# A change to a kernel

A Trainium2 kernel in raw Bass. Each change is traced through the code before it is run; then its result is given, and at the end why.

## The inputs

From the reference program:

~~~python
kernel_name = 'mk_adaln_attn_ffn_d1_seqx_r4_6fad38'
~~~

The reference program's inputs, by name, type and shape:

~~~text
x: float32 [64, 64, 512]
itok_B_0_7: int32 [64]
fside_8xS_0: float32 [8, 64]
itok_B_0_6: int32 [64]
L0_cond_weights: float32 [8, 64, 64]
L0_attn_WA: float32 [512, 256]
L0_attn_bA: float32 [256]
L0_attn_WB: float32 [256, 64]
L0_attn_bB: float32 [64]
L0_attn_WC: float32 [256, 1024]
L0_attn_bC: float32 [1024]
L0_attn_WUQ: float32 [128, 2048]
L0_attn_WUK: float32 [128, 2048]
L0_attn_WUV: float32 [128, 2048]
L0_attn_WZ: float32 [2048, 512]
L0_attn_bZ: float32 [512]
L0_cond2_W: float32 [512, 512]
L0_cond2_A: float32 [8, 16, 512]
L0_cond2_Bm: float32 [8, 512, 16]
L0_cond2_scalings: float32 [8]
L0_ffn_Wg: float32 [512, 4]
L0_ffn_bg: float32 [4]
L0_ffn_W1: float32 [4, 512, 2048]
L0_ffn_W2: float32 [4, 2048, 512]
~~~

## The kernel

This version passes the check below. Parts that the changes do not touch are left out, as marked.

~~~python
from contextlib import ExitStack
import numpy as np
import concourse.bass as bass
from concourse import mybir
F32 = mybir.dt.float32
F32R = mybir.dt.float32r
BF16 = mybir.dt.bfloat16
I32 = mybir.dt.int32
U32 = mybir.dt.uint32
ALU = mybir.AluOpType
ACT = mybir.ActivationFunctionType
AX = mybir.AxisListType.X
P = 128
B, C, T = 64, 64, 512
NSUB, NADAPT, RANK = 8, 8, 16
NH, DH, DR, L = 16, 128, 64, 128
SCALE = float(np.float32((DH + DR) ** -0.5))
MASKED = -1.0e30
TC = T // P
GB = 8
NG = B // GB
GT = GB * C
NPAIR = GT // P
NU = NH // 2
NTOK = B * C
NT = NTOK // P
NE, HID = 4, 2048
CAP = NTOK // NE
NCH = CAP // P
HC = HID // P
BITS = 3
TRIALS = 30 // BITS
# ... lines 33 to 39 stand in the diff
    def rope(feature, size):
        theta = np.exp(-(feature // 2).astype(np.float32) / np.float32(size)
                       * np.log(np.float32(10000.0))).astype(np.float32)
        angle = (np.arange(1, C + 1, dtype=np.float32)[None] * theta[:, None]).astype(np.float32)
        sign = np.where(feature % 2 == 0, -1.0, 1.0).astype(np.float32)[:, None]
        return np.cos(angle), np.sin(angle) * sign
    p = np.arange(P)
    pairs = [rope(u * P + p, DR * NH) for u in range(NU)]
    cosk, sink = rope(p % DR, DR)
# ... lines 49 to 57 stand in the diff
        "trial": np.broadcast_to(trial.view(np.float32), (P, CANDS * TRIALS)),
    }
def const_table(name):
    columns = const_columns()
    return np.concatenate([columns[n] for n in TABLES[name]], 1).astype(np.float32)
def split_product(nc, out, pairs, start=True, stop=True):
    last = None
    for n, ((ah, al), (bh, bl)) in enumerate(pairs):
        nc.tensor.matmul(out, ah, bh, start=start and n == 0, stop=False)
        nc.tensor.matmul(out, ah, bl, start=False, stop=False)
        last = nc.tensor.matmul(out, al, bh, start=False, stop=stop and n == len(pairs) - 1)
    return last
def spread_weights(nc, K, dve, g, batches):
    for j in batches:
        h, n = j % 2, j // 2
        rows = slice(h * C, (h + 1) * C)
        s = dve.value_load(K["subj"][0:1, bass.ds(g * GB + j, 1)], min_val=0, max_val=NSUB - 1)
        nc.vector.tensor_copy(K["wblk"][rows, n, rows], K["wsub"][rows, bass.ds(s, 1), :].squeeze(1)
                              ).then_inc(K.sems["wblk_ready"], 1)
def absorb_weights(nc, K, A, W):
    HG = NH // 4
    with ExitStack() as ctx:
        def sb(name, shape, dt=F32):
            return ctx.enter_context(nc.sbuf_tensor(name, shape, dt))
        def bank(name):
            return ctx.enter_context(nc.psum_tensor(name, [P, 512], F32))
        def sem(name):
            return ctx.enter_context(nc.semaphore(name))
# ... lines 86 to 89 left out
        wc = sb("wc_raw", [P, 2, DR * NH])
        wb = sb("wb_raw", [P, 2, DR])
        upT = {n: sb(f"upT_{n}", [P, 2, 512]) for n in "qkv"}
        bank_t = {n: bank(f"w_t{n}") for n in "qkv"}
        bank_a = bank("w_a")
        bank_m = [bank(f"w_m{i}") for i in range(4)]
# ... lines 96 to 107 left out
        block = ctx.enter_context(nc.Block())
        wz_d = A["WZ"].rearrange("(h d) n -> d h n", d=DH)
        @block.sync
        def _(sp):
            sp.dma_start(K["always"][:, :], A["always"]).then_inc(consts_in, 16)
            def up_chunk(i):
                cols = slice(i * 4 * DH, (i + 1) * 4 * DH)
# ... lines 115 to 133 left out
        def _(act):
            with nc.allow_non_contiguous_dma(reason="a few small vectors, once"):
                act.dma_start(K["subj"][:, :], A["subj"].partition_broadcast(NSUB)).then_inc(small_in, 16)
                for h in range(2):
                    act.dma_start(K["bB"][h * DR:(h + 1) * DR, :],
                                  A["bB"].rearrange("(p o) -> p o", o=1)).then_inc(small_in, 16)
                    act.dma_start(K["wsub"][h * C:(h + 1) * C, :, :],
# ... lines 141 to 146 left out
                act.dma_start(K["attend"][:, :], A["attend"]).then_inc(small_in, 16)
# ... lines 148 to 168 left out
            nc.scalar.copy(W["WBh"][:, :, :, :],
                           wb[:, :, :].unsqueeze(2).to_broadcast([P, 2, 2, DR])).then_inc(s_hi, 1)
        @block.gpsimd
        def _(pool):
# ... lines 173 to 180 left out
            nc.gpsimd.tensor_tensor(W["WBl"][:, :, :, :],
                                    wb[:, :, :].unsqueeze(2).to_broadcast([P, 2, 2, DR]),
                                    W["WBh"][:, :, :, :].bitcast(F32), ALU.subtract).then_inc(s_lo, 1)
        @block.vector
        def _(dve):
# ... lines 186 to 191 left out
            for i in range(HG):
# ... lines 193 to 203 left out
                if i == 1:
                    dve.wait_ge(small_in, SMALL)
                    nc.vector.tensor_scalar(K["sel"][:, :], K["subj"][:, :], K.parts["part"][0:NSUB, :], None,
                                            ALU.is_equal).then_inc(zeroed, 1)
                    dve.wait_ge(zeroed, 2)
                if i in (1, 2):
                    spread_weights(nc, K, dve, 0, range((i - 1) * GB // 2, i * GB // 2))
            dve.wait_ge(sum_mm, 1)
            nc.vector.tensor_copy(K["colsum"][:, :], bank_t["k"][:, 0:4].rearrange("p (i two) -> p i two", two=2)[:, :, 0])
        @block.tensor
        def _(pe):
            def transposes(i):
                for n in "qkv":
# ... lines 217 to 221 left out
                    for j in range(4):
                        h = 4 * i + j
                        last = nc.tensor.transpose(bank_t[n][:, j * P:(j + 1) * P], up[n][:, h * P:(h + 1) * P],
                                                   K.parts["ident"])
# ... lines 226 to 228 left out
            for i in range(HG):
# ... lines 230 to 236 left out
                for j in range(4):
                    cols = slice(j * P, (j + 1) * P)
# ... lines 239 to 250 left out
            for i in range(2):
                for c in range(TC):
                    last = nc.tensor.matmul(bank_t["k"][:, 2 * i:2 * i + 2], wa[:, c, i * L:(i + 1) * L],
                                            K.parts["ones"][:, 0:2], start=c == 0, stop=c == TC - 1)
            last.then_inc(sum_mm, 1)
def lora_tiles(K):
    return (K["wblk"][:, :, :].rearrange("p n d -> p (n d)"),
            K["wsub"][:, :, :].rearrange("p n d -> p (n d)").rearrange("p (c n r) -> p c n r", c=TC, n=NADAPT))
HB = NH // 2
UB = NU // 2
STEPS = 2 * NPAIR
def attention(nc, K, A, W, out):
    with ExitStack() as ctx:
        def sb(name, shape, dt=F32):
            return ctx.enter_context(nc.sbuf_tensor(name, shape, dt))
        def bank(name):
            return ctx.enter_context(nc.psum_tensor(name, [P, 512], F32))
        def sem(name):
# ... lines 269 to 275 stand in the diff
        cond_h = nc.alloc_sbuf_tensor_at("cond_h", [P, TC, GT], F32R, offset=region)
        cond_l = nc.alloc_sbuf_tensor_at("cond_l", [P, TC, GT], F32R, offset=region + half_region)
        kv32, q32 = sb("kv32", [P, GT + C]), sb("q32", [P, GT])
        lat32 = (kv32[:, 0:GT], q32[:, :])
        lat_h, lat_l = sb("lat_h", [P, 2, GT], F32R), sb("lat_l", [P, 2, GT], F32R)
        kv_tok = sb("kv_tok", [P, GB, L])
        q_rope = sb("q_rope", [P, UB, GT])
        raw, swapped = sb("rope_raw", [P, GT]), sb("rope_swapped", [P, GT])
        lat_bias = (raw, swapped)
        bias_sel = swapped[0:NSUB, :].rearrange("n (b d) -> n b d", b=GB)
        score = sb("score", [P, HB, C])
        prob = sb("prob", [P, 2, HB, C])
        rmax, rsum, rinv = sb("rmax", [P, HB]), sb("rsum", [P, HB]), sb("rinv", [P, HB])
        wait_here = sb("wait_here", [1, 1])
        probT = sb("probT", [P, UB, P])
# ... lines 291 to 297 stand in the diff
            kvt_mm kvt_ev keys_mm qr_mm raw_ev swap_ev cos_ev sin_ev rope_done ka_mm ka_ev s_mm score_ev max_ev sub_ev
            exp_ev sum_ev inv_ev prob_ev pt_mm pt_ev mix0_mm mix1_mm mix0_hi mix1_hi mix0_lo mix1_lo wz_mm x2_ev""".split()
        S = {n: sem("at_" + n) for n in names}
        S.update((n, K.sems[n]) for n in ("x_in", "wblk_ready"))
        xres_in = K.xres_in
        x2_out = K.x2_out
        block = ctx.enter_context(nc.Block())
        x_d = A["x"].rearrange("(g n j) c t -> g (j c) n t", n=NPAIR, j=2)
        out_d = out.rearrange("(g n j) c t -> g (j c) n t", n=NPAIR, j=2)
        NR = NU + 1
        def over_groups(eng, first, body):
            first()
# ... lines 310 to 313 left out
        def _(sp):
            def first():
                pass
            def body(g, more):
# ... lines 318 to 330 left out
                for t in range(NPAIR):
                    sp.wait_ge(S["x2_ev"], g * STEPS + NPAIR + t + 1)
# ... lines 333 to 335 left out
                        sp.dma_start(x_res[:, t - 1, :], x_d[g + 1, :, t - 1, :]).then_inc(xres_in[t - 1], 16)
                if more:
                    sp.wait_ge(x2_out[1], g * 32 + 32)
                    sp.dma_start(x_res[:, NPAIR - 1, :], x_d[g + 1, :, NPAIR - 1, :]).then_inc(xres_in[NPAIR - 1], 16)
            over_groups(sp, first, body)
        @block.gpsimd
        def _(pool):
            def bias_rows(g):
                pool.wait_ge(S["rope_done"], g * NR)
                nc.gpsimd.tensor_tensor(bias_sel[:, :, :],
                                        K["sel"][:, bass.ds(g * GB, GB)].unsqueeze(2).to_broadcast([NSUB, GB, C]),
                                        K["fside"][:, :].unsqueeze(1).to_broadcast([NSUB, GB, C]),
# ... lines 348 to 357 stand in the diff
                nc.gpsimd.tensor_tensor(q_rope[:, u % UB, :].rearrange("p (b t) -> p b t", b=GB),
                                        raw[:, :].rearrange("p (b t) -> p b t", b=GB),
                                        cos.unsqueeze(1).to_broadcast([P, GB, C]), ALU.mult).then_inc(S["cos_ev"], 1)
            def gated(g, i):
                pool.wait_ge(S["inv_ev"], g * STEPS + i + 1)
                nc.gpsimd.tensor_tensor(prob[:, i % 2, :, :], prob[:, i % 2, :, :],
                                        rinv[:, :].unsqueeze(2).to_broadcast([P, HB, C]),
                                        ALU.mult).then_inc(S["prob_ev"], 1)
            def residual_bias(g, t):
                pool.wait_ge(xres_in[t], g * 16 + 16)
                nc.gpsimd.tensor_tensor(x_res[:, t, :], x_res[:, t, :], K["bZ"][:, :],
                                        ALU.add).then_inc(S["xres_biased"], 1)
            def project_front(g):
                keys_cos(g)
                for u in range(UB):
                    q_cos(g, u)
            def first():
# ... lines 375 to 399 left out
            over_groups(pool, first, body)
        @block.scalar
        def _(act):
            def latent_bias(g):
                act.wait_ge(S["bias_mm"], g + 1)
                for i in range(2):
                    nc.scalar.activation(lat_bias[i][:, :], bank_p[0][:, :], ACT.Identity, bias=K["bA"][:, i:i + 1],
                                         scale=K["colsum"][:, i:i + 1]).then_inc(S["lb_ev"], 1)
# ... lines 408 to 417 left out
            def keys_raw(g):
                act.wait_ge(S["lat_ev"], g * 2 + 2)
                act.wait_ge(S["keys_mm"], g + 1)
                nc.scalar.activation(raw[:, :], bank_p[1][:, :], ACT.Identity, bias=K["bB"][:, 0:1]
                                     ).then_inc(S["raw_ev"], 1)
            def q_raw(g, u):
                act.wait_ge(S["qr_mm"], g * NU + u + 1)
                act.wait_ge(S["swap_ev"], g * NR + u + 1)
                act.wait_ge(S["cos_ev"], g * NR + u + 1)
                nc.scalar.activation(raw[:, :], bank_p[u % 2][:, :], ACT.Identity, bias=K["bC"][:, u:u + 1]
                                     ).then_inc(S["raw_ev"], 1)
            def keys_absorbed(g, h):
                act.wait_ge(S["ka_mm"], g * NH + h + 1)
# ... lines 431 to 437 stand in the diff
                               ).then_inc(S["pt_ev"], 1)
            def mix_hi(g, i):
                for h in range(2):
                    act.wait_ge(S[("mix0_mm", "mix1_mm")[h]], g * STEPS + i + 1)
                    nc.scalar.copy(mix_h[:, i % 2, h, :, :], bank_m[h][:, :].rearrange("p (u q) -> p u q", u=UB)
                                   ).then_inc(S[("mix0_hi", "mix1_hi")[h]], 1)
            def first():
                latent_bias(0)
                for c in range(TC):
                    cond_hi(0, c)
                latent_hi(0, 0)
                latent_hi(0, 1)
                keys_raw(0)
                for u in range(UB):
                    q_raw(0, u)
                for h in range(HB):
# ... lines 454 to 458 left out
            def body(g, more):
# ... lines 460 to 465 left out
                for u in range(UB, NU):
# ... lines 467 to 495 left out
                if more:
                    keys_raw(g + 1)
                    for u in range(UB):
                        q_raw(g + 1, u)
                    for h in range(HB):
# ... lines 501 to 509 left out
            over_groups(act, first, body)
        @block.vector
        def _(dve):
# ... lines 513 to 516 left out
            def latent(g, i):
                dve.wait_ge(S["lb_ev"], g * 2 + 2)
                dve.wait_ge(S["lat_mm"], g * 2 + i + 1)
                nc.vector.tensor_tensor(lat32[i], bank_p[1 - i][:, :], lat_bias[i][:, :],
                                        ALU.add).then_inc(S["lat_ev"], 1)
            def wrap_keys(g):
                nc.vector.tensor_tensor(kv32[:, GT:GT + C], bank_p[1][:, 0:C], lat_bias[0][:, 0:C],
                                        ALU.add).then_inc(S["wrap_ev"], 1)
# ... lines 525 to 528 left out
            def turn(r, sin):
                dve.wait_ge(S["raw_ev"], r + 1)
                dve.wait_ge(S["rope_done"], r)
                nc.vector.memset(wait_here[:, :], 0.0)
                nc.vector.stream_shuffle(swapped[:, :], raw[:, :], [i ^ 1 for i in range(32)]
                                         ).then_inc(S["swap_ev"], 1)
                dve.wait_ge(S["swap_ev"], r + 1)
                v = swapped[:, :].rearrange("p (b t) -> p b t", b=GB)
                nc.vector.tensor_tensor(v, v, sin.unsqueeze(1).to_broadcast([P, GB, C]), ALU.mult
                                        ).then_inc(S["sin_ev"], 1)
                dve.wait_ge(S["sin_ev"], r + 1)
            def keys_rope(g):
                r = g * NR
# ... lines 542 to 552 stand in the diff
                dve.wait_ge(S["cos_ev"], r + 1)
                nc.vector.tensor_tensor(q_rope[:, u % UB, :], q_rope[:, u % UB, :], swapped[:, :], ALU.add
                                        ).then_inc(S["rope_done"], 1)
            def mix_lo(g, i):
                for h in range(2):
                    dve.wait_ge(S[("mix0_hi", "mix1_hi")[h]], g * STEPS + i + 1)
                    nc.vector.tensor_tensor(mix_l[:, i % 2, h, :, :], bank_m[h][:, :].rearrange("p (u q) -> p u q", u=UB),
                                            mix_h[:, i % 2, h, :, :].bitcast(F32), ALU.subtract
                                            ).then_inc(S[("mix0_lo", "mix1_lo")[h]], 1)
            def per_head(row):
                return row[:, :].unsqueeze(2).to_broadcast([P, HB, C])
            def less_max(g, i, first=False):
                n = g * STEPS + i + 1
# ... lines 566 to 574 stand in the diff
                dve.wait_ge(S["max_ev"], n)
                nc.vector.tensor_tensor(score[:, :, :], score[:, :, :], per_head(rmax),
                                        ALU.subtract).then_inc(S["sub_ev"], 1)
            def softmax_sum(g, i, first=False):
                n = g * STEPS + i + 1
                dve.wait_ge(S["exp_ev"], n)
                nc.vector.tensor_reduce(rsum[:, :], prob[:, i % 2, :, :], AX, ALU.add).then_inc(S["sum_ev"], 1)
                dve.wait_ge(S["sum_ev"], n)
                if not first:
                    dve.wait_ge(S["prob_ev"], n - 1)
                nc.vector.reciprocal(rinv[:, :], rsum[:, :]).then_inc(S["inv_ev"], 1)
            def x2_tile(g, i):
# ... lines 587 to 589 left out
                dve.wait_ge(S["wz_mm"], g * STEPS + i + 1)
                nc.vector.tensor_tensor(x_res[:, t, :], bank_o[:, :], x_res[:, t, :],
                                        ALU.add).then_inc(S["x2_ev"], 1)
# ... lines 593 to 596 left out
            def first():
# ... lines 598 to 605 left out
                for u in range(UB):
                    queries_rope(0, u)
                less_max(0, 0, first=True)
                softmax_sum(0, 0, first=True)
# ... lines 610 to 673 left out
            over_groups(dve, first, body)
        @block.tensor
        def _(pe):
            def bias_rows(g, first=False):
                pe.wait_ge(S["bias_sel_ready"], g + 1)
                if not first:
                    pe.wait_ge(S["ka_ev"], g * NH - 1)
                nc.tensor.matmul(bank_p[0][:, :], K.parts["ones"][0:NSUB, :], bias_sel[:, :, :].rearrange("n b d -> n (b d)"),
                                 start=True, stop=True).then_inc(S["bias_mm"], 1)
            def cond(g, c, first=False):
                if c == 0:
                    pe.wait_ge(S["x_in"], g * 16 + 16)
                    pe.wait_ge(S["wblk_ready"], g * GB + GB)
                    if not first:
# ... lines 688 to 703 left out
            def kv_tokens(g):
                pe.wait_ge(S["wrap_ev"], g + 1)
                for k in range(2):
                    pe.wait_ge(S["ka_ev"], g * NH + HB - 1 + k)
                    for n in range(4):
                        b = 4 * k + n
                        last = nc.tensor.transpose(bank_p[k][:, n * P:(n + 1) * P], kv32[:, b * C:b * C + P],
                                                   K.parts["ident"])
# ... lines 712 to 719 left out
            def q_rope_mm(g, u):
                if u == UB:
                    pe.wait_ge(S["kvt_ev"], g * 2 + 1)
                elif u == UB + 1:
# ... lines 724 to 726 left out
                cols = slice(u * P, (u + 1) * P)
# ... lines 728 to 730 left out
            def keys_absorbed(g, h):
                if h % HB < 2:
                    pe.wait_ge(S["raw_ev"], g * NR + h // HB * UB + 4 + h % HB)
                else:
                    pe.wait_ge(S["ka_ev"], g * NH + h - 1)
                cols = slice(h * P, (h + 1) * P)
                split_product(nc, bank_p[h % 2][:, :], [((W["Ah"][:, cols], W["Al"][:, cols]),
                                                         (lat_h[:, 0, :], lat_l[:, 0, :]))]
                              ).then_inc(S["ka_mm"], 1)
            def scores(g, i, first=False):
                hb, n = i // NPAIR, i % NPAIR
                if n == 0:
# ... lines 743 to 759 stand in the diff
                pe.wait_ge(S["pt_ev"], g * STEPS + i)
                for u in range(UB):
                    last = nc.tensor.transpose(bank_t[:, u * P:(u + 1) * P],
                                               prob[:, i % 2, 2 * u:2 * u + 2, :].rearrange("p h k -> p (h k)"),
                                               K.parts["ident"])
                last.then_inc(S["pt_mm"], 1)
            def mix(g, i):
                n = i % NPAIR
                if i == 0:
                    pe.wait_ge(S["kvt_ev"], g * 2 + 2)
                pe.wait_ge(S["pt_ev"], g * STEPS + i + 1)
                pe.wait_ge(S["mix0_lo"], g * STEPS + i)
                pe.wait_ge(S["mix1_lo"], g * STEPS + i)
                last = {}
                for j in range(2):
                    for h in range(2):
                        rows = slice(h * C, (h + 1) * C)
                        toks = slice(j * C, (j + 1) * C)
                        last[h] = nc.tensor.matmul(bank_m[h][:, :].rearrange("p (u q) -> p u q", u=UB)[:, :, toks],
                                                   kv_tok[rows, (2 * n + j - h) % GB, :], probT[rows, :, toks],
# ... lines 780 to 782 left out
            def wz(g, i, heads):
                hb = i // NPAIR
                for k in heads:
                    h, u = k // UB, k % UB
                    if k == 0:
                        pe.wait_ge(S["mix0_lo"], g * STEPS + i + 1)
                        pe.wait_ge(S["x2_ev"], g * STEPS + i)
                    if k == UB:
                        pe.wait_ge(S["mix1_lo"], g * STEPS + i + 1)
                    head = HB * hb + 2 * u + h
                    last = split_product(nc, bank_o[:, :], [((mix_h[:, i % 2, h, u, :], mix_l[:, i % 2, h, u, :]),
                                                             (W["Mh"][:, head, :], W["Ml"][:, head, :]))],
                                         start=k == 0, stop=k == HB - 1)
                    if k == HB - 1:
                        last.then_inc(S["wz_mm"], 1)
            def first():
                bias_rows(0, first=True)
                for c in range(TC):
                    cond(0, c, first=True)
                latent(0, 0)
                latent(0, 1)
                rope_keys(0)
                for u in range(UB):
                    q_rope_mm(0, u)
# ... lines 807 to 813 stand in the diff
                scores(g, 2)
                mix(g, 0)
                prob_transpose(g, 1)
                scores(g, 3)
                mix(g, 1)
                for u in range(UB):
                    q_rope_mm(g, UB + u)
                    wz(g, 0, (2 * u, 2 * u + 1))
                prob_transpose(g, 2)
                keys_absorbed(g, 8)
                keys_absorbed(g, 9)
# ... lines 825 to 829 left out
                scores(g, 4)
                prob_transpose(g, 3)
                wz(g, 2, range(HB))
                mix(g, 3)
                scores(g, 5)
                wz(g, 3, range(HB))
                prob_transpose(g, 4)
                scores(g, 6)
# ... lines 838 to 841 left out
                scores(g, 7)
                mix(g, 5)
                if more:
# ... lines 845 to 859 left out
                    for u in range(UB):
# ... lines 861 to 871 left out
                    scores(g + 1, 0)
                    wz(g, 6, (6, 7))
                    mix(g, 7)
                    scores(g + 1, 1)
                    kv_tokens(g + 1)
                    wz(g, 7, range(HB))
                else:
                    wz(g, 4, range(HB))
# ... lines 880 to 882 left out
                    wz(g, 5, range(4, HB))
# ... lines 884 to 886 left out
                    wz(g, 6, range(4, HB))
                    wz(g, 7, range(HB))
            over_groups(pe, first, body)
# ... lines 890 to 896 left out
CH = BT // P
PAIR = 2
def pair0_tiles(K):
    tile = K["pair0"][:, :, :].rearrange("p c n -> p (c n)")
    half = TC * PAIR * P
    return (tile[:, 0:half].rearrange("p (c k n) -> p c k n", c=TC, k=PAIR),
            tile[:, half:].rearrange("p (k n) -> p k n", k=PAIR))
# ... lines 904 to 906 left out
def load_pair0(nc, K, sp, A, e):
    (w1, w2), (w1_d, w2_d) = pair0_tiles(K), expert_weights(A)
    with nc.allow_non_contiguous_dma(reason="rows of 1 KiB"):
        sp.dma_start(w1.rearrange("p c k n -> p c (k n)"), w1_d[e, 0]).then_inc(K.sems["pair0_in"], 16)
    sp.dma_start(w2, w2_d[e, 0]).then_inc(K.sems["pair0_in"], 16)
def routing(nc, K, A, x2, flat, R):
    with ExitStack() as ctx:
        def sb(name, shape, dt=F32):
            return ctx.enter_context(nc.sbuf_tensor(name, shape, dt))
        def bank(name):
            return ctx.enter_context(nc.psum_tensor(name, [P, 512], F32))
        def sem(name):
            return ctx.enter_context(nc.semaphore(name))
        NR = NADAPT * RANK
        EJ = NE * NT
        load_table(nc, ctx, K, "route")
        c = K.parts
# ... lines 924 to 936 left out
        logitT = sb("logitT", [2 * NE, GT])
        x_in_sb = (K["x_res"], K["rows"])
        HALF = TC * GT * 4
        half_at = {("h", 1): K["xh_at"] + HALF, ("l", 1): K["xl_at"] + HALF, ("h", 2): nc.sbuf_base}
        late_h = sb("xTh", [P, SLOTS - 2, TC, GT], F32R)
        half_at["h", 3] = half_at["h", 2] + HALF
        half_at["l", 2] = nc.sbuf_base
        late_l = sb("xTl", [P, SLOTS - 2, TC, GT], F32R)
        xTh = [K["xh"][:, k, :, :] for k in range(2)] + [late_h[:, k, :, :] for k in range(SLOTS - 2)]
        xTl = [K["xl"][:, k, :, :] for k in range(2)] + [late_l[:, k, :, :] for k in range(SLOTS - 2)]
        low32 = sb("low32", [NR, GT])
        lowh, lowl = sb("lowh", [NR, SLOTS, GT], F32R), sb("lowl", [NR, SLOTS, GT], F32R)
        flat_sb = sb("flat_sb", [P, 4, T])
        logit = sb("logit", [P, NT, NE])
        bank_t = [bank(f"r_t{i}") for i in range(TC)]
        bank_x, bank_l, bank_f = bank("r_x"), bank("r_l"), [bank("r_f0"), bank("r_f1")]
# ... lines 953 to 962 left out
        above = K["rows"][:, :, :].rearrange("p n t -> p (n t)")[:, 0:NE * CANDS * NT].rearrange(
# ... lines 964 to 982 left out
        lo_halves = [nc.alloc_sbuf_tensor_at(f"is_lo{slot}{half}", [P, 2, LQ, P], BF16, offset=half_at[half, slot])
                     for slot in (1, 2) for half in ("h", "l")]
# ... lines 985 to 995 left out
        S = {n: sem("rt_" + n) for n in names}
# ... lines 997 to 1001 left out
        block = ctx.enter_context(nc.Block())
# ... lines 1003 to 1021 left out
        def _(pool):
            pool.wait_ge(S["fl_mm"], row_free)
            pool.wait_ge(S["hi_ready"], 1)
            for e in range(NE):
                mine = slice(e * NT, (e + 1) * NT)
                nc.gpsimd.tensor_tensor(row[e][:, :, :, :], is_hi[:, mine, :].unsqueeze(2).to_broadcast([P, NT, NV, NCH]),
                                        value[:, mine, :].unsqueeze(3).to_broadcast([P, NT, NV, NCH]),
                                        ALU.mult).then_inc(S["row_ready"], 1)
# ... lines 1030 to 1032 left out
            for k in range(CH):
                pool.indirect_dma_start(K["rows"][:, k, :], None, flat,
# ... lines 1035 to 1078 left out
        def _(dve):
# ... lines 1080 to 1091 left out
            def front(g):
# ... lines 1093 to 1095 left out
                if g == 0:
# ... lines 1097 to 1099 left out
                    link(v.tensor_scalar(lora_sel[:, :], lora_sel[:, :], scal[:, :], None, ALU.mult))
                dve.wait_ge(S["low_mm"], g + 1)
                v.tensor_tensor(low32[:, :].rearrange("p (b t) -> p b t", b=GB),
                                bank_x[:, :].rearrange("p (b t) -> p b t", b=GB),
                                lora_sel[:, group_of(g) * GB:(group_of(g) + 1) * GB].unsqueeze(2).to_broadcast([NR, GB, C]),
                                ALU.mult).then_inc(S["low_ev"], 1)
# ... lines 1106 to 1108 left out
            def logits_out(g):
                dve.wait_ge(S["lg_mm"], g + 1)
                v.tensor_tensor(logit[:, group_of(g) * NPAIR:(group_of(g) + 1) * NPAIR, :],
                                bank_l[:, 0:NPAIR * NE].rearrange("p (t e) -> p t e", e=NE),
                                bg[:, :].unsqueeze(1).to_broadcast([P, NPAIR, NE]), ALU.add).then_inc(S["lg_ev"], 1)
# ... lines 1114 to 1123 left out
            for k in range(NE):
                one = logit[:, :, k:k + 1]
                if k + 1 < NE:
                    v.tensor_tensor(cmpk[:, k, :, k + 1:NE], one.to_broadcast([P, NT, NE - 1 - k]),
                                    logit[:, :, k + 1:NE], ALU.is_ge)
                if k:
                    v.tensor_tensor(cmpk[:, k, :, 0:k], one.to_broadcast([P, NT, k]), logit[:, :, 0:k], ALU.is_gt)
            link(v.tensor_reduce(lmax[:, :], logit[:, :, :], AX, ALU.max))
            link(v.tensor_reduce(rank[:, :, :], cmpk[:, :, :, :].rearrange("p k j e -> p j e k"), AX, ALU.add))
            link(v.tensor_scalar(top[:, :, :], rank[:, :, :], 1.5, None, ALU.is_lt))
            link(v.tensor_tensor(ex[:, :, :], logit[:, :, :], lmax[:, :].unsqueeze(2).to_broadcast([P, NT, NE]),
                                 ALU.subtract))
            link(v.tensor_scalar(ex[:, :, :], ex[:, :, :], -87.0, None, ALU.max))
            link(v.tensor_scalar(ey[:, :, :], ex[:, :, :], float(np.float32(np.log2(np.e))), 12582912.0,
                                 ALU.mult, ALU.add))
            link(v.tensor_scalar(ek[:, :, :], ey[:, :, :], 12582912.0, None, ALU.subtract))
            link(v.scalar_tensor_tensor(out=ex[:, :, :], in0=ek[:, :, :], scalar=-0.693359375, in1=ex[:, :, :],
                                        op0=ALU.mult, op1=ALU.add))
            link(v.scalar_tensor_tensor(out=ex[:, :, :], in0=ek[:, :, :], scalar=2.12194440e-4, in1=ex[:, :, :],
                                        op0=ALU.mult, op1=ALU.add))
            coefficients = [1.0 / n for n in (5040.0, 720.0, 120.0, 24.0, 6.0, 2.0, 1.0)]
            link(v.tensor_scalar(ep[:, :, :], ex[:, :, :], coefficients[0], None, ALU.mult))
            for k in coefficients[1:]:
                link(v.scalar_tensor_tensor(out=ep[:, :, :], in0=ep[:, :, :], scalar=k, in1=ex[:, :, :],
                                            op0=ALU.add, op1=ALU.mult))
            link(v.tensor_scalar(ei[:, :, :], ek[:, :, :], 127.0, 8388608.0, ALU.add, ALU.mult))
            link(v.scalar_tensor_tensor(out=e2[:, :, :], in0=ep[:, :, :], scalar=1.0,
                                        in1=ei[:, :, :].bitcast(F32), op0=ALU.add, op1=ALU.mult))
            link(v.tensor_tensor(e2[:, :, :], e2[:, :, :], top[:, :, :], ALU.mult))
            link(v.tensor_reduce(esum[:, :], e2[:, :, :], AX, ALU.add))
            link(v.reciprocal(einv[:, :], esum[:, :]))
            link(v.tensor_tensor(gate[:, :, :].rearrange("p e j -> p j e"), e2[:, :, :],
                                 einv[:, :].unsqueeze(2).to_broadcast([P, NT, NE]), ALU.mult))
            link(v.scalar_tensor_tensor(out=key[:, :, :].rearrange("p e j -> p j e"), in0=top[:, :, :], scalar=-1.0,
                                        in1=gate[:, :, :].rearrange("p e j -> p j e"), op0=ALU.add, op1=ALU.add))
            counts = [0]
            val = value[:, :, :].rearrange("p (e j) v -> p e j v", e=NE)
            meanwhile = [
                lambda: v.tensor_copy(ones_b[:, :], c["ones"]),
                lambda: v.tensor_copy(before_b[:, :], c["before"]),
# ... lines 1164 to 1169 left out
                lambda: v.tensor_copy(val[:, :, :, 0], c["tile"].unsqueeze(1).to_broadcast([P, NE, NT])),
                lambda: v.tensor_copy(val[:, :, :, 1], c["part"].unsqueeze(2).to_broadcast([P, NE, NT])),
# ... lines 1172 to 1175 left out
            def total(mask, width):
                link(v.tensor_reduce(count[:, :, 0:width], mask, AX, ALU.add))
# ... lines 1178 to 1186 left out
            link(v.tensor_scalar(positive[:, :].unsqueeze(2), totals[:, :, 0:1], float(CAP), None, ALU.is_ge))
            link(v.memset(thr[:, :], 0))
            for i in range(TRIALS):
                trial = c["trial"][:, CANDS * i:CANDS * (i + 1)].bitcast(I32)
                link(v.tensor_tensor(cand[:, :, :], thr[:, :].unsqueeze(2).to_broadcast([P, NE, CANDS]),
                                     trial.unsqueeze(1).to_broadcast([P, NE, CANDS]), ALU.bitwise_or))
                link(v.tensor_tensor(above[:, :, :, :], key[:, :, :].unsqueeze(2).to_broadcast([P, NE, CANDS, NT]),
                                     cand[:, :, :].bitcast(F32).unsqueeze(3).to_broadcast([P, NE, CANDS, NT]),
                                     ALU.is_ge))
                total(above[:, :, :, :], CANDS)
                link(v.tensor_scalar(hit[:, :, :], totals, float(CAP), float(1 << (BITS * (TRIALS - 1 - i))),
                                     ALU.is_ge, ALU.mult))
                with nc.allow_low_precision(reason="at most seven equal powers of two: exact"):
                    link(v.tensor_reduce(step_bits[:, :], hit[:, :, :], AX, ALU.add))
                link(v.tensor_tensor(thr[:, :], thr[:, :], step_bits[:, :], ALU.bitwise_or))
            link(v.tensor_tensor(thrf[:, :], thr[:, :].bitcast(F32), positive[:, :], ALU.mult))
            link(v.scalar_tensor_tensor(out=thrf[:, :], in0=positive[:, :], scalar=-1.0, in1=thrf[:, :],
                                        op0=ALU.add, op1=ALU.add))
            limit = thrf[:, :].unsqueeze(2).to_broadcast([P, NE, NT])
            link(v.tensor_tensor(over[:, :, :], key[:, :, :], limit, ALU.is_gt))
            link(v.tensor_tensor(same[:, :, :], key[:, :, :], limit, ALU.is_equal))
            total(over[:, :, :].unsqueeze(2), 1)
            link(v.tensor_scalar(need[:, :].unsqueeze(2), totals[:, :, 0:1], -1.0, float(CAP), ALU.mult, ALU.add))
# ... lines 1210 to 1212 left out
            link(v.tensor_tensor(chosen[:, :, :], earlier, need[:, :].unsqueeze(2).to_broadcast([P, NE, NT]),
                                 ALU.is_lt))
            link(v.tensor_tensor(chosen[:, :, :], chosen[:, :, :], same[:, :, :], ALU.mult))
            link(v.tensor_tensor(chosen[:, :, :], chosen[:, :, :], over[:, :, :], ALU.add))
            v.tensor_copy(mark[:, :, :], chosen[:, :, :]).then_inc(S["prefix_ready"], 1)
            dve.wait_ge(S["prefix_mm"], 2)
            link(v.scalar_tensor_tensor(out=rest[:, 0, :, :], in0=earlier, scalar=1.0, in1=chosen[:, :, :],
                                        op0=ALU.add, op1=ALU.mult))
# ... lines 1221 to 1225 left out
            v.tensor_tensor(is_hi[:, :, :],
                            slot_hi[:, :, :].rearrange("p e j -> p (e j)").unsqueeze(2).to_broadcast([P, EJ, NCH]),
                            c["iota"][:, 0:NCH].unsqueeze(1).to_broadcast([P, EJ, NCH]),
                            ALU.is_equal).then_inc(S["hi_ready"], 1)
            def lo_tiles(q):
                e, j = q * LQ // NT, q * LQ % NT
                v.tensor_tensor(is_lo(q), iota_b[:, :].unsqueeze(1).to_broadcast([P, LQ, P]),
                                slot_lo[:, e, j:j + LQ].unsqueeze(2).to_broadcast([P, LQ, P]),
# ... lines 1234 to 1237 left out
            for e in range(NE):
                dve.wait_ge(S["list_mm"], (e + 1) * NT)
                link(v.tensor_copy(listed[:, :, :], LIST_BANK[e][:, 0:NV * NCH].rearrange("p (v c) -> p v c", v=NV)))
                v.scalar_tensor_tensor(out=R["token"][:, e * NCH:(e + 1) * NCH], in0=listed[:, 0, :], scalar=float(P),
                                       in1=listed[:, 1, :], op0=ALU.mult, op1=ALU.add)
                link(v.tensor_tensor(tokf[:, :], listed[:, 2, :], listed[:, 3, :], ALU.add))
                v.tensor_tensor(R["gate"][:, e * NCH:(e + 1) * NCH], tokf[:, :], listed[:, 4, :], ALU.add).then_inc(S["list_ev"], 1)
# ... lines 1245 to 1248 left out
        def _(pe):
# ... lines 1250 to 1293 left out
            def operands(g, t):
                s, cols = slot_of(g), slice(t * P, (t + 1) * P)
                return [(xTh[s][:, i, cols], xTl[s][:, i, cols]) for i in range(TC)] + [(lowh[:, s, cols],
                                                                                         lowl[:, s, cols])]
            def logitsT(g):
# ... lines 1299 to 1303 left out
                parts = [(xTh[s][:, i, :], xTl[s][:, i, :]) for i in range(TC)] + [(lowh[:, s, :], lowl[:, s, :])]
                for i, part in enumerate(parts):
# ... lines 1306 to 1342 left out
            def prefix():
# ... lines 1344 to 1348 left out
                for j in range(NT - 1):
                    last = nc.tensor.matmul(out[:, :, j + 1:NT], ones_b[:, :],
                                            mark[:, :, j:j + 1].to_broadcast([P, NE, NT - 1 - j]),
# ... lines 1352 to 1373 left out
            for k in range(CH):
                pe.wait_ge(first_in[k], 16)
                for i in range(TC):
                    last = nc.tensor.transpose(bank_t[i][:, k * P:(k + 1) * P], K["rows"][:, k, i * P:(i + 1) * P], ident)
                    if k == CH - 1:
                        last.then_inc(S["xt_mm"], 1)
def experts(nc, K, A, out, flat, R):
    with ExitStack() as ctx:
        def sb(name, shape, dt=F32):
            return ctx.enter_context(nc.sbuf_tensor(name, shape, dt))
        def bank(name):
            return ctx.enter_context(nc.psum_tensor(name, [P, 512], F32))
        def sem(name):
            return ctx.enter_context(nc.semaphore(name))
# ... lines 1388 to 1391 left out
        rows = K["rows"]
# ... lines 1393 to 1406 left out
        bank_x = [bank("e_x0"), bank("e_x1")]
        bank_h = [bank("e_h0"), bank("e_h1")]
        bank_y = [bank(f"e_y{i}") for i in range(CH)]
        names = """w1_hi w1_lo w2_hi w2_lo index_in index_out xt_mm xt_hi xt_lo h_mm h_act h_hi h_lo
            y_mm y_ev scattered here""".split()
        S = {n: sem("ex_" + n) for n in names}
# ... lines 1413 to 1415 left out
        block = ctx.enter_context(nc.Block())
# ... lines 1417 to 1420 left out
        def over_batches(eng, first, body):
            first()
# ... lines 1423 to 1441 left out
        def _(sp):
            def load(e, m):
# ... lines 1444 to 1446 left out
                with nc.allow_non_contiguous_dma(reason="rows of 1 KiB"):
# ... lines 1448 to 1458 left out
        def _(pool):
# ... lines 1460 to 1472 left out
            def take_waits(b, k):
                pool.wait_ge(waited[k], b + 1)
                nc.gpsimd.tensor_tensor(wait_here[:, 1 + k:2 + k], wait_here[:, 0:1], wait_here[:, 0:1],
                                        ALU.add).then_inc(waited[k], 1)
            def gather(b):
                pool.wait_ge(S["index_in"], b)
                take_waits(b, 0)
                for c in range(CH):
                    pool.indirect_dma_start(rows[:, c, :], None, flat,
                                            bass.IndirectOffsetOnAxis(ap=tok_in[:, c:c + 1], axis=0)
                                            ).then_inc(S["rows_in"], 16)
            def scatter(b, chunks):
# ... lines 1485 to 1488 left out
                for c in chunks:
                    pool.indirect_dma_start(out_rows, bass.IndirectOffsetOnAxis(ap=tok_out[:, c:c + 1], axis=0),
                                            y_sb[:, c, :], None, compute_op=ALU.add).then_inc(S["scattered"], 16)
            def first():
# ... lines 1493 to 1513 left out
            over_batches(pool, first, body)
        @block.scalar
        def _(act):
# ... lines 1517 to 1544 left out
            def first():
# ... lines 1546 to 1564 left out
            over_batches(act, first, body)
        @block.vector
        def _(dve):
# ... lines 1568 to 1581 left out
            def gated(b):
                dve.wait_ge(S["y_mm"], b * HC + HC + Y0)
                for c in (1, 3):
                    nc.vector.tensor_scalar(y_sb[:, c, :], bank_y[c][:, :], R["gate"][:, bass.ds(b * CH + c, 1)],
                                            None, ALU.mult).then_inc(S["y_ev"], 1)
            def first():
# ... lines 1588 to 1607 left out
            over_batches(dve, first, body)
        @block.tensor
        def _(pe):
# ... lines 1611 to 1615 left out
            def spend(n, k, start=False, stop=False):
                pe.wait_ge(S["h_lo"], n + 1)
                pe.wait_ge(S["w2_lo"], n + 1)
                for c in range(CH):
                    cols = slice(c * P, (c + 1) * P)
# ... lines 1621 to 1623 left out
            def x_transposes(b, i):
                pe.wait_ge(S["rows_in"], b * CH * 16)
                for c in range(CH):
                    last = nc.tensor.transpose(bank_x[i % 2][:, c * P:(c + 1) * P], rows[:, c, i * P:(i + 1) * P],
                                               K.parts["ident"])
# ... lines 1629 to 1631 left out
            def first():
# ... lines 1633 to 1664 left out
            over_batches(pe, first, body)
class Kept(dict):
    pass
def load_table(nc, ctx, K, name):
    K[name] = ctx.enter_context(nc.sbuf_tensor(f"table_{name}", [P, sum(TABLES[name].values())], F32))
    at = 0
    for part, width in TABLES[name].items():
        K.parts[part] = K[name][:, at:at + width]
        at += width
def block_program(nc, A, out):
    with ExitStack() as ctx:
        K = Kept()
        K.parts = {}
        load_table(nc, ctx, K, "always")
        K["stage"] = ctx.enter_context(nc.sbuf_tensor("stage", [P, NPAIR, T], F32))
        K.sems = {n: ctx.enter_context(nc.semaphore(n)) for n in ("x_in", "wblk_ready", "w_in", "pair0_in", "rows_in")}
        K.xres_in = [ctx.enter_context(nc.semaphore(f"xres_in{t}")) for t in range(NPAIR)]
        K.x2_out = [ctx.enter_context(nc.semaphore(f"x2_out{k}")) for k in range(2)]
        for name, shape in (("x_res", [P, NPAIR, T]), ("wsub", [P, NSUB, C]), ("wblk", [P, NPAIR, P]), ("wg", [P, TC, NE])):
            K[name] = ctx.enter_context(nc.sbuf_tensor(name, shape, F32))
        with ExitStack() as early:
            def eb(name, shape, dt=F32):
                return early.enter_context(nc.sbuf_tensor(name, shape, dt))
            load_table(nc, early, K, "attend")
# ... lines 1689 to 1695 stand in the diff
                     Ah=eb("Ah", [P, NH * L], F32R), Al=eb("Al", [P, NH * L], F32R),
                     Mh=eb("Mh", [P, NH, T], F32R), Ml=eb("Ml", [P, NH, T], F32R))
            absorb_weights(nc, K, A, W)
            attention(nc, K, A, W, out)
        flat = nc.dram_tensor("flat_dram", (NTOK, T), F32, kind="Internal").ap()
        R = dict(token=ctx.enter_context(nc.sbuf_tensor("slot_token", [P, NE * NCH], I32)),
                 gate=ctx.enter_context(nc.sbuf_tensor("slot_gate", [P, NE * NCH], F32)))
        K["rows"] = ctx.enter_context(nc.sbuf_tensor("rows", [P, CH, T], F32))
        for name in ("xh", "xl"):
            K[name + "_at"] = nc.sbuf_base
            K[name] = ctx.enter_context(nc.sbuf_tensor(name, [P, 2, TC, BT], F32R))
# ... lines 1707 to 1714 left out
def kernel(**inputs):
# ... lines 1716 to 1718 left out
    arrays = {f"in_{short}_dram": np.ascontiguousarray(inputs[name]) for short, name in _INS.items()}
# ... lines 1720 to 1722 left out
    out = nc.dram_tensor("out_0_dram", (B, C, T), F32, kind="ExternalOutput").ap()
# ... lines 1724 to 1726 left out
~~~

## The check

Each version is built for the chip and then run in the instruction-level simulator with its race detector on. The run must end, and the outputs must be finite and agree with the reference within bounds. A version can fail by a data race, a semaphore race, a deadlock, NaN or inf, wrong values, a read of memory that it has not written, or a refusal by the build. The simulator fills memory that was never written with NaN and refuses most reads of bytes that still belong to an earlier tile.

## Change 1, to the kernel above

~~~diff
--- before.py
+++ after.py
@@ -33,7 +33,7 @@
 CANDS = 2 ** BITS - 1
 TABLES = {
     "always": {"ident": P, "ones": P, "part": 1},
-    "attend": {"mask": C, "cosq": NU * C, "sinq": NU * C, "cosk": 2 * C, "sink": C},
+    "attend": {"mask": NU // 2 * C, "cosq": NU * C, "sinq": NU * C, "cosk": C, "sink": C},
     "route": {"before": P, "iota": P, "adapter": 1, "tile": NT, "fold": NE, "trial": CANDS * TRIALS},
 }
 def const_columns():
@@ -49,9 +49,9 @@
     trial = np.array([c << (BITS * (TRIALS - 1 - i)) for i in range(TRIALS) for c in range(1, CANDS + 1)], np.int32)
     return {
         "ident": np.eye(P), "ones": np.ones((P, P)), "part": p[:, None],
-        "mask": np.where(np.arange(C)[None] <= (p % C)[:, None], 0.0, MASKED),
+        "mask": np.tile(np.where(np.arange(C)[None] <= (p % C)[:, None], 0.0, MASKED), (1, NU // 2)),
         "cosq": np.concatenate([c for c, _ in pairs], 1), "sinq": np.concatenate([s for _, s in pairs], 1),
-        "cosk": np.concatenate([cosk * (p[:, None] // DR == h) for h in range(2)], 1), "sink": sink,
+        "cosk": cosk, "sink": sink,
         "before": p[:, None] < p[None], "iota": np.broadcast_to(p[None], (P, P)), "adapter": p[:, None] // RANK,
         "tile": np.broadcast_to(np.arange(NT)[None], (P, NT)),
         "fold": p[:, None] % NE == np.arange(NE)[None],
@@ -269,7 +269,7 @@
             return ctx.enter_context(nc.semaphore(name))
         x_cond = K["stage"]
         x_res = K["x_res"]
-        kblk = K["kblk"]
+        k_rope = K["k_rope"]
         region = nc.sbuf_base
         kabs = sb("k_absorbed", [P, HB, GT])
         half_region = TC * GT * 4
@@ -291,7 +291,7 @@
         mix_h = sb("mix_h", [P, 2, 2, UB, P], F32R)
         mix_l = sb("mix_l", [P, 2, 2, UB, P], F32R)
         bank_p = [bank("bank_p0"), bank("bank_p1")]
-        bank_s = [bank("bank_s0"), bank("bank_s1")]
+        bank_s = ctx.enter_context(nc.psum_tensor("bank_s", [P, 2, 512], F32))
         bank_t, bank_o = bank("bank_t"), bank("bank_o")
         bank_m = [bank("bank_m0"), bank("bank_m1")]
         names = """xres_biased wrap_ev bias_sel_ready bias_mm lb_ev cond_mm cond_hi cond_lo lat_mm lat_ev lat_hi lat_lo
@@ -348,10 +348,10 @@
                                         ALU.mult).then_inc(S["bias_sel_ready"], 1)
             def keys_cos(g):
                 pool.wait_ge(S["raw_ev"], g * NR + 1)
-                nc.gpsimd.tensor_tensor(kblk[:, :, :, :],
-                                        raw[:, :].rearrange("p (b t) -> p b t", b=GB).unsqueeze(2).to_broadcast([P, GB, 2, C]),
-                                        K.parts["cosk"].rearrange("p (h t) -> p h t", h=2).unsqueeze(1).to_broadcast(
-                                            [P, GB, 2, C]), ALU.mult).then_inc(S["cos_ev"], 1)
+                nc.gpsimd.tensor_tensor(k_rope[:, :].rearrange("p (b t) -> p b t", b=GB),
+                                        raw[:, :].rearrange("p (b t) -> p b t", b=GB),
+                                        K.parts["cosk"].unsqueeze(1).to_broadcast([P, GB, C]),
+                                        ALU.mult).then_inc(S["cos_ev"], 1)
             def q_cos(g, u):
                 pool.wait_ge(S["raw_ev"], g * NR + u + 2)
                 cos = K.parts["cosq"][:, u * C:(u + 1) * C]
@@ -431,7 +431,8 @@
                 nc.scalar.copy(kabs[:, h % HB, :], bank_p[h % 2][:, :]).then_inc(S["ka_ev"], 1)
             def exps(g, i):
                 act.wait_ge(S["sub_ev"], g * STEPS + i + 1)
-                nc.scalar.activation(prob[:, i % 2, :, :], score[:, :, :], ACT.Exp).then_inc(S["exp_ev"], 1)
+                nc.scalar.activation(prob[:, i % 2, :, :].rearrange("p (u h) t -> p h u t", h=2),
+                                     score[:, :, :].rearrange("p (h u) t -> p h u t", h=2), ACT.Exp).then_inc(S["exp_ev"], 1)
             def prob_transposed(g, i):
                 act.wait_ge(S["pt_mm"], g * STEPS + i + 1)
                 nc.scalar.copy(probT[:, :, :], bank_t[:, :].rearrange("p (u q) -> p u q", u=UB)
@@ -542,11 +543,8 @@
                 dve.wait_ge(S["lat_ev"], g * 2 + 2)
                 turn(r, K.parts["sink"])
                 dve.wait_ge(S["cos_ev"], r + 1)
-                for h in range(2):
-                    rows = slice(h * DR, (h + 1) * DR)
-                    last = nc.vector.tensor_tensor(kblk[rows, :, h, :], kblk[rows, :, h, :],
-                                                   swapped[rows, :].rearrange("p (b t) -> p b t", b=GB), ALU.add)
-                last.then_inc(S["rope_done"], 1)
+                nc.vector.tensor_tensor(k_rope[:, :], k_rope[:, :], swapped[:, :], ALU.add
+                                        ).then_inc(S["rope_done"], 1)
             def queries_rope(g, u):
                 r = g * NR + 1 + u
                 turn(r, K.parts["sinq"][:, u * C:(u + 1) * C])
@@ -566,9 +564,9 @@
                 dve.wait_ge(S["s_mm"], n)
                 if not first:
                     dve.wait_ge(S["exp_ev"], n - 1)
-                nc.vector.scalar_tensor_tensor(out=score[:, :, :],
-                                               in0=bank_s[i % 2][:, :].rearrange("p (h t) -> p h t", h=HB), scalar=SCALE,
-                                               in1=K.parts["mask"].unsqueeze(1).to_broadcast([P, HB, C]),
+                nc.vector.scalar_tensor_tensor(out=score[:, :, :].rearrange("p (h u) t -> p h (u t)", h=2),
+                                               in0=bank_s[:, :, 0:UB * C], scalar=SCALE,
+                                               in1=K.parts["mask"].unsqueeze(1).to_broadcast([P, 2, UB * C]),
                                                op0=ALU.mult, op1=ALU.add).then_inc(S["score_ev"], 1)
                 dve.wait_ge(S["score_ev"], n)
                 nc.vector.tensor_reduce(rmax[:, :], score[:, :, :], AX, ALU.max).then_inc(S["max_ev"], 1)
@@ -743,17 +741,20 @@
                     pe.wait_ge(S["ka_ev"], g * NH + HB * (hb + 1))
                     pe.wait_ge(S["rope_done"], g * NR + 1 + UB * (hb + 1))
                 if not first:
-                    pe.wait_ge(S["score_ev"], g * STEPS + i - 1)
+                    pe.wait_ge(S["score_ev"], g * STEPS + i)
                 half = [slice(j * C, (j + 1) * C) for j in range(2)]
                 tok = [slice((2 * n + j) * C, (2 * n + j + 1) * C) for j in range(2)]
-                for j in range(2):
-                    nc.tensor.matmul(bank_s[i % 2][half[j], :], q32[:, tok[j]], kabs[:, :, tok[j]],
-                                     start=True, stop=False)
+                for h in range(2):
+                    for j in range(2):
+                        nc.tensor.matmul(bank_s[half[j], h, 0:UB * C].rearrange("p (u t) -> p u t", u=UB), q32[:, tok[j]],
+                                         kabs[:, :, tok[j]].rearrange("p (u h) t -> p h u t", h=2)[:, h, :, :],
+                                         start=True, stop=False)
                 for u in range(UB):
-                    for j in range(2):
-                        last = nc.tensor.matmul(bank_s[i % 2][half[j], u * P:(u + 1) * P], q_rope[:, u, tok[j]],
-                                                kblk[:, 2 * n + j, :, :].rearrange("p h t -> p (h t)"),
-                                                start=False, stop=u == UB - 1)
+                    for h in range(2):
+                        rows = slice(h * DR, (h + 1) * DR)
+                        for j in range(2):
+                            last = nc.tensor.matmul(bank_s[half[j], h, u * C:(u + 1) * C], q_rope[rows, u, tok[j]],
+                                                    k_rope[rows, tok[j]], start=False, stop=u == UB - 1)
                 last.then_inc(S["s_mm"], 1)
             def prob_transpose(g, i):
                 pe.wait_ge(S["prob_ev"], g * STEPS + i + 1)
@@ -807,7 +808,7 @@
                 for h in range(HB):
                     keys_absorbed(0, h)
                 scores(0, 0, first=True)
-                scores(0, 1, first=True)
+                scores(0, 1)
                 kv_tokens(0)
             def body(g, more):
                 prob_transpose(g, 0)
@@ -1689,7 +1690,7 @@
             K.update(bA=eb("bA", [P, 2]), bC=eb("bC", [P, NU]), bB=eb("bB", [P, 1]), bZ=eb("bZ", [P, T]),
                      fside=eb("fside", [NSUB, C]), subj=eb("subj", [NSUB, B], I32),
                      sel=eb("sel", [NSUB, B]),
-                     colsum=eb("colsum", [P, 2]), kblk=eb("k_blocks", [P, GB, 2, C]))
+                     colsum=eb("colsum", [P, 2]), k_rope=eb("k_rope", [P, GT]))
             W = dict(WAh=eb("WAh", [P, TC, 2 * L], F32R), WAl=eb("WAl", [P, TC, 2 * L], F32R),
                      WCh=eb("WCh", [P, 2, DR * NH], F32R), WCl=eb("WCl", [P, 2, DR * NH], F32R),
                      WBh=eb("WBh", [P, 2, 2, DR], F32R), WBl=eb("WBl", [P, 2, 2, DR], F32R),
~~~

### Trace

Step 1. The hunks in order.
- Tables: `mask` goes from C to `NU // 2 * C` = 256 columns, and `cosk` from 2C to C.
- `const_columns`: the mask is tiled 4 times, and `cosk` loses its half selector.
- `attention`: `k_rope` replaces `kblk`.
- PSUM: two one-bank tensors become `bank_s` [P, 2, 512].
- Pool `keys_cos` writes `k_rope`.
- ACT `exps` permutes heads between `score` and `prob`.
- DVE `keys_rope` becomes one add.
- DVE `less_max` reads both banks at once and uses the wide mask.
- PE `scores` has a new wait, and bank, row tile and column indices change.
- PE `first`: `scores(0, 1)` loses `first=True`.
- Allocation: `k_rope` [P, GT] replaces `k_blocks`.

Step 2. Do the table widths agree? The `attend` columns total 256 + 512 + 512 + 64 + 64. `np.tile(..., (1, NU // 2))` gives [128, 256], and `cosk` from `rope(p % DR, DR)` is [128, 64]. `load_table` cuts parts by the same widths. SBUF growth: mask +192 columns, cosk −64, so +512 bytes. `k_rope` holds 512 floats against 1024, so −2048 bytes. Space shrinks.

Step 3. Is `k_rope` a full key copy in both partition halves? `WBh` broadcasts its operand to two copies of DR, `bB` is loaded to both halves `h * DR:(h + 1) * DR`, and `sink` already used `p % DR`. So rows 0–63 and 64–127 both hold the 64 rope features. The old block-diagonal zeros existed to let one K=128 product serve two heads; the new code uses K=64 with `rows` on both operands. Row start is 0 or 64 on both `q_rope` and `k_rope`, which is a legal tile position.

Step 4. Who orders `k_rope`? Pool writes it after `raw_ev >= g*NR+1` and increments `cos_ev`; the DVE waits `cos_ev >= r+1`, adds in place, and increments `rope_done`. PE waits `rope_done >= g*NR+1+UB*(hb+1)`; for g=0, hb=0 that is 5: keys plus four query turns. `swapped` comes from `turn`, which waits `sin_ev`; the next `turn` waits `rope_done >= r`, so the single increment still protects `swapped`. For the next group, could Pool overwrite keys that scores(g,7) still reads? `keys_raw(g+1)` needs `keys_mm`, raised by a product issued for g+1 inside the `if more` part, which stands after scores(g,7). The Trainium skill's TensorE page says matmuls complete in program order, so the reads have ended. No gap there.

Step 5. Head mapping. For bank h, column block u, the absorbed product takes `kabs` viewed "p (u h) t -> p h u t" at h, so head 2u+h. The rope product takes `q_rope[rows h, u]`, also head 2u+h, at columns u*64. Head 5 (u=2, h=1) lands in bank 1, columns 128–191, from both products. Shapes: lhsT [128, 64], moving [128, 4, 64], output [64, 4, 64], which is 256 columns within one bank. They agree.

Step 6. `less_max`: `score` viewed "p (h u) t -> p h (u t)" is [P, 2, 256], as are in0 and in1. Mask column u*64+t depends on t only. So slot h*4+u of `score` is head 2u+h. `rmax` is reduced and subtracted in that same slot order. `exps` reads "(h u)" and writes `prob` as "(u h)": slot 5 of `score` (h=1, u=1) goes to `prob` slot 3 = 2*1+1. `rsum` and `rinv` are computed from `prob` and applied to `prob`, so that order is consistent. `prob_transpose` takes `2 * u:2 * u + 2`, the old order. Values hold. Only one tensor input is PSUM, and the advanced details page of the Trainium skill allows one instruction to read several PSUM banks.

Step 7. Accumulation bits. For each (h, j), one `start=True` covers bank h, partitions of half j (quadrants 0–1 or 2–3), columns 0–255. A start on (0, j=1) touches other quadrants than (0, j=0), and (1, j) another bank. All four starts come before any rope product. Rope products for u=0..3 then add onto set bits, once per column block. No start clears an open group, and columns 256–511 are never read.

Step 8. Do two row tiles meet in one bank? The PSUM page warns that different row tiles may not write one bank at once. Row tile 0 writes only `bank_s[..., 0, ...]`, row tile 64 only bank 1. The K=128 products occupy both row halves, so a rope product on the same column half uses cells that the full product occupied; on the other column half the partitions differ, which is allowed. After u=0,h=1 the loop goes back to u=1,h=0: bank 0 again with row tile 0. The split by h is what keeps this clean. The single `s_mm` increment sits on u=3, h=1, j=1, the last product, and completion is in program order.

Step 9. `bank_s` is now single-buffered. scores(g,i) waits `score_ev >= g*8+i`. g=0, i=1: 1, the read of step 0 finished. i=4: 4 reads done. g=1, i=0: 8, so step 7 of group 0 was read. Only scores(0,0) skips, with nothing before it. The increment is on the PSUM-reading instruction itself. Bank count: 2 + 2 + 1 + 1 + 2 = 8, and it begins after two whole banks.

Step 10. Can the tighter wait close a cycle? scores(0,1) waits on less_max(0,0), which stands in the DVE's `first` and needs only `s_mm` 1; anything before it needing `kv_tokens(0)` would already have blocked the rope turns that scores(0,0) needs. scores(g,2) waits on less_max(g,1), which needs `s_mm` of step 1 and exp of step 0; both are upstream, since prob_transpose(g,0) already consumed step 0. A cycle would need the DVE to place mix_lo(g,0) before less_max(g,1), because mix(g,0) follows scores(g,2). The DVE's body, lines 610 to 673, is left out. scores(g,4) waits for less_max(g,3), while wz(g,2) comes later; prob_transpose(g,3) precedes wz(g,2) and already forces less_max(g,3) before x2 of step 2. scores(g+1,1) waits for less_max(g+1,0), after mix(g,7); a cycle there would need x2_tile(g,7) first on the DVE. The printed part of `first` ends with less_max and softmax_sum of step 0, so a body that hands over the same state runs less_max(g+1,0) as its lookahead. Nothing printed shows a cycle.

Step 11. `prob` reuse: exps(i) follows scores(i), which PE issues after prob_transpose(i−2) as before. `score` is still protected by `exp_ev >= n-1`.

Step 12. Weighing up. No printed line gives wrong values, a race or an illegal operand. The one open risk is deadlock through the unseen DVE order. The riskiest new access is the K=64 products from two row tiles, closed by `bank_s[half[j], h, u * C:(u + 1) * C]`; the reuse of `bank_s` is closed by `pe.wait_ge(S["score_ev"], g * STEPS + i)`. The forecast is a pass.

Verdict before the run: it passes the check (chance of passing: 80 in 100).

### Result

The version passed the check. It also gave the right result on a Trainium2 chip.

## Why change 1 passed

A near version failed with a data race:

~~~text
PsumBankConflict: PSUM bank conflict (core 0): DVE READ(bank_s) and the earlier PE WRITE(bank_s) both use PSUM bank 2, partitions 0-31, and nothing orders them: the earlier instruction is PE instruction #204 and engine DVE is only synchronized with PE instructions through #203.
Prior Instruction I-2081 :  PE Matmult out=[dt.float32@bank_s_set:[[1024, 64], [1, 256]]] in=[dt.float32@k_absorbed_set+128:[[4096, 128], [1024, 4], [1, 64]], dt.float32@q32_set+128:[[512, 128], [1, 64]]] start_tensor_calc=True stop_tensor_calc=False tile_size=(128, 64) tile_position=(0, 0) 
[cut]
~~~

From that version to this one:

~~~diff
--- before.py
+++ after.py
@@ -809,5 +809,5 @@
                     keys_absorbed(0, h)
                 scores(0, 0, first=True)
-                scores(0, 1, first=True)
+                scores(0, 1)
                 kv_tokens(0)
             def body(g, more):
~~~

The easiest place to break was PSUM. The change replaces two score banks, alternating by `i % 2`, with one two-bank `bank_s`, and every step rewrites the same columns 0–255 of both its banks. Step 1 can therefore no longer be written while the DVE reads step 0.

Two lines order this. `scores` waits `pe.wait_ge(S["score_ev"], g * STEPS + i)`, and `score_ev` is incremented by the instruction in `less_max` that reads both banks. That wait sits under `if not first`, so `scores(0, 1)` must drop `first=True`. Only `scores(0, 0)`, with no earlier read, now skips it.

The near version kept the flag. Its message names a PE write with `q32_set+128` and `k_absorbed_set+128`: token offset 128, the first product of step 1. The DVE read of `bank_s` was synchronized only through #203, likely the last product of step 0, through `s_mm`; #204 had no order with it. In the kernel before the change the flag was harmless, because step 1 wrote `bank_s[1]` while step 0 was read from `bank_s[0]`.

The rule comes from the message and from the PSUM page of the Trainium skill: two engines on one bank and quadrant must be ordered.

The K=64 products also hold: the row tile at 0 writes only half h=0 and the one at 64 only h=1, so these two tiles never share a bank.

The trace in hindsight. The forecast was right. Step 9 decided it: it noted that `bank_s` is "now single-buffered", ran the wait for i=1 to value 1, and found that "Only scores(0,0) skips". In the near version `scores(0, 1)` skips the wait too.

Step 10 rested on the left-out DVE body, guessing its lookahead order; the run settles the deadlock doubt for this version. Step 4's order across groups and step 11's reuse of `prob` rest partly on left-out PE lines. Step 8's row-tile argument stands on the code and the PSUM page.

To carry over. When a change merges two alternating PSUM banks into one buffer, recount the reuse wait for every step and check each call that skips it: a `first=True` that was safe for the second step is then no longer safe.
